# A change to a kernel

A Trainium2 kernel in Tile. Each change is traced through the code before it is run; then its result is given, and at the end why.

## The inputs

The reference program's inputs, by name, type and shape:

~~~text
x: float32 [12500, 64]
src: int32 [212500]
dst: int32 [212500]
edge_attr_64: float32 [212500, 64]
edge_weight1: float32 [212500, 1]
L0_gnn_conv1_Wl: float32 [64, 64]
L0_gnn_conv1_bl: float32 [64]
L0_gnn_conv1_Wr: float32 [64, 64]
L0_gnn_mlp_W1: float32 [64, 64]
L0_gnn_mlp_b1: float32 [64]
L0_gnn_mlp_W2: float32 [64, 64]
L0_gnn_mlp_b2: float32 [64]
L0_gnn_conv2_Wl: float32 [64, 64]
L0_gnn_conv2_bl: float32 [64]
L0_gnn_conv2_Wr: float32 [64, 64]
L1_gnn_u: float32 [16, 64]
L1_gnn_W1: float32 [128, 64]
L1_gnn_b1: float32 [64]
L1_gnn_g1: float32 [64]
L1_gnn_be1: float32 [64]
L1_gnn_W2: float32 [128, 64]
L1_gnn_b2: float32 [64]
L1_gnn_g2: float32 [64]
L1_gnn_be2: float32 [64]
L2_gnn_weight: float32 [64, 64]
L2_gnn_h_bias: float32 [64]
L3_gnn_W: float32 [64, 64]
L3_gnn_b: float32 [64]
~~~

## The kernel

This version passes the check below. Parts that the changes do not touch are left out, as marked.

~~~python
from contextlib import ExitStack
import concourse.bass as bass
import concourse.tile as tile
from concourse import mybir
from concourse._compat import with_exitstack
from concourse.masks import make_identity
F32 = mybir.dt.float32
I32 = mybir.dt.int32
BF16 = mybir.dt.bfloat16
F16 = mybir.dt.float16
AF = mybir.ActivationFunctionType
ALU = mybir.AluOpType
AX = mybir.AxisListType
ET = mybir.EngineType
PSUM = bass.MemoryType.PSUM
P = 128
F = 64
T3 = 3 * F
D = 4
G0 = 480
BIG = 4.0e6
J = 8
CH = P * J
W = 128
EPS = 1e-5
MARGIN = 64
# ... lines 27 to 29 left out
IN_RANGE = "a node index, a flag, or the number of windows between two node indices"
def edge_groups(n_edges):
    out, e = [], 0
    while e < n_edges or len(out) % J:
        n = min(2 * P, n_edges - e)
        assert n % 2 == 0
        out += [(e, n // 2), (e + n // 2, n // 2)]
        e += n
    return out
def static_windows(n_nodes, n_edges):
    last = -(-n_nodes // P) * P - 1
    out = []
    for e, n in edge_groups(n_edges):
        lo = e * n_nodes // n_edges - MARGIN
        hi = (e + n) * n_nodes // n_edges + MARGIN
        lo, hi = min(max(lo, 0), last), min(max(hi, 0), last)
        if n < P:
            hi = last
        out.append((lo // P, hi // P - lo // P + 1))
    return out
class Net:
    def __init__(self, tc, aps, n_edges):
        self.tc, self.nc = tc, tc.nc
        self.x, self.src, self.dst, self.att, self.ea, self.wts, self.wbd, self.cols, self.rows, self.wins, self.edst, self.esrc, self.out = aps
        self.E = n_edges
        self.N = self.x.shape[0]
        self.NB = -(-self.N // P)
        self.NP = self.NB * P
        self.NG = self.src.shape[1]
        self.NCH = self.NG // J
        self.full = self.N // P
        self.tail = self.N - self.full * P
    def constants(self, const):
        nc = self.nc
        NG = self.NG
        self.srci = const.tile([P, NG], I32, name="srci")
        nc.sync.dma_start(self.srci, self.src)
        self.wt = const.tile([F, 11, F], F32, name="wt")
        nc.sync.dma_start(self.wt, self.wts)
        self.wb = const.tile([P, P], F32, name="wb")
        nc.scalar.dma_start(self.wb, self.wbd)
        self.col = const.tile([P, 8], F32, name="col")
        nc.sync.dma_start(self.col, self.cols)
        self.row = const.tile([P, 4, F], F32, name="row")
        nc.scalar.dma_start(self.row, self.rows)
        self.ident = const.tile([P, P], F32, name="ident")
        make_identity(nc, self.ident)
        self.i64 = self.ident[0:F, 0:F]
        self.identb = const.tile([P, P], BF16, name="identb")
        nc.vector.tensor_copy(self.identb, self.ident)
        self.bad = const.tile([P, 4], F32, name="bad")
        nc.vector.memset(self.bad, 0.0)
        iota_i = const.tile([P, 4 * P], I32, name="iota_i")
        nc.gpsimd.iota(iota_i, pattern=[[1, 4 * P]], base=0, channel_multiplier=0)
        self.iota = const.tile([P, 3 * P], F32, name="iota")
        nc.vector.tensor_copy(self.iota, iota_i[:, 0 : 3 * P])
        self.ramp = {}
        for n in (2, 3):
            w = -(-n * P // 6) * 2
            ramp = const.tile([P, 3, w + 2], F16, name=f"ramp{n}")
            for r in range(3):
                nc.vector.tensor_copy(ramp[:, r, 0:w], iota_i[:, r * w : (r + 1) * w])
            self.ramp[n] = ramp[:, :, 0:w]
        self.line = const.tile([P, 4 * P], F16, name="line")
        nc.vector.tensor_copy(self.line, iota_i)
        self.drel = const.tile([P, NG], F32, name="drel")
        self.epst = const.tile([P, 1], F32, name="epst")
        nc.vector.memset(self.epst, EPS)
        self.w1 = const.tile([P, F], F32, name="w1")
        self.w2 = const.tile([P, F], F32, name="w2")
# ... lines 100 to 102 left out
        self.wlr2 = const.tile([F, 2 * F], F32, name="wlr2")
        nc.vector.tensor_copy(self.wlr2, self.wt[:, WL2 : WR2 + 1, :].rearrange("p a f -> p (a f)"))
    def check_windows(self, prep):
        nc = self.nc
        NG = self.NG
        dsti = prep.tile([P, NG], I32, name="dsti")
        nc.scalar.dma_start(dsti, self.dst)
        wn = prep.tile([P, 2, NG], F32, name="wn")
        nc.sync.dma_start(wn, self.wins)
        nc.vector.tensor_copy(self.drel, dsti)
        nc.vector.tensor_tensor(self.drel, self.drel, wn[:, 0, :], ALU.subtract)
        over = prep.tile([P, NG], F32, name="over")
        nc.vector.tensor_tensor(over, self.drel, wn[:, 1, :], ALU.is_ge)
        under = prep.tile([P, NG], F32, name="under")
        nc.vector.tensor_single_scalar(under, self.drel, 0.0, ALU.is_lt)
        nc.vector.tensor_tensor(over, over, under, ALU.max)
        nc.vector.tensor_reduce(self.bad[:, 0:1], over, AX.X, ALU.max)
    def verdict(self, pool, psum):
        nc = self.nc
        part = pool.tile([P, 1], F32, name="part")
        nc.vector.tensor_reduce(part, self.bad, AX.X, ALU.max)
        pt = psum.tile([1, P], F32, name="pt")
        nc.tensor.transpose(pt[0:1, :], part, self.ident)
        worst = pool.tile([1, 1], F32, name="worst")
        nc.vector.tensor_reduce(worst, pt[0:1, :], AX.X, ALU.max)
        badi = pool.tile([1, 1], I32, name="badi")
        nc.vector.tensor_single_scalar(badi, worst, 0.0, ALU.is_gt)
        return self.nc.values_load(
            badi[0:1, 0:1], min_val=0, max_val=1, skip_runtime_bounds_check_because=IN_RANGE
        )
    def row_bias(self, r, nb):
        return self.row[:, r, :][:, None, :].to_broadcast([P, nb, F])
    def affine(self, scale, bias, mean, var, gamma, beta):
        nc = self.nc
        nc.scalar.activation(scale, var, AF.Sqrt, bias=self.epst[0 : scale.shape[0], :])
        nc.vector.reciprocal(scale, scale)
        nc.vector.tensor_tensor(scale, scale, gamma, ALU.mult)
        nc.vector.tensor_tensor(bias, mean, scale, ALU.mult)
        nc.vector.tensor_tensor(bias, beta, bias, ALU.subtract)
    def edge_bn(self, pool, stats, n_stats):
        nc = self.nc
        col = self.col
        mv = pool.tile([P, 2], F32, name="mvh")
        nc.vector.bn_aggr(mv, stats[:, 0:n_stats, :].rearrange("p a b -> p (a b)"))
        mo = pool.tile([P, 2], F32, name="mo")
        nc.sync.dma_start(mo[0:F, :], mv[F:P, :])
        nc.scalar.dma_start(mo[F:P, :], mv[0:F, :])
        half = pool.tile([P, 3], F32, name="half")
        nc.vector.tensor_tensor(half[:, 0:2], mv, mo, ALU.add)
        nc.vector.tensor_single_scalar(half[:, 0:2], half[:, 0:2], 0.5, ALU.mult)
        nc.vector.tensor_tensor(half[:, 2:3], mv[:, 0:1], half[:, 0:1], ALU.subtract)
        nc.vector.tensor_tensor(half[:, 2:3], half[:, 2:3], half[:, 2:3], ALU.mult)
        nc.vector.tensor_tensor(half[:, 1:2], half[:, 1:2], half[:, 2:3], ALU.add)
        sb = pool.tile([P, 2], F32, name="sb")
        self.affine(sb[:, 0:1], sb[:, 1:2], half[:, 0:1], half[:, 1:2], col[:, G1 : G1 + 1], col[:, BE1 : BE1 + 1])
        return sb
    def tail_stats(self, stats, n_stats, h):
        for q in range(J // 2):
            n = edge_groups(self.E)[(self.NCH - 1) * J + 2 * q][1]
            if n:
                self.nc.vector.bn_stats(stats[:, n_stats, :], h[:, q * P : q * P + n])
                n_stats += 1
        return n_stats
def together(main, n_main, side, n_side, start=0):
    made = 0
    for i, _ in enumerate(main):
        want = n_side * max(0, i + 1 - start) // max(1, n_main - start)
        while made < want and next(side, None) is None:
            made += 1
    for _ in side:
        pass
@with_exitstack
def fast(ctx: ExitStack, net: Net):
    tc, nc = net.tc, net.nc
    N, NB, NP, NG, NCH, E = net.N, net.NB, net.NP, net.NG, net.NCH, net.E
    wt, col, ident, i64, row = net.wt, net.col, net.ident, net.i64, net.row
    wins = static_windows(N, E)
    bmax = max(b0 + n - 1 for b0, n in wins[:G0])
    dmin = min(b0 for b0, _ in wins[G0:])
    HB = NB // 2
    assert NB % 2 == 0 and G0 % J == 0 and dmin <= bmax + 1
    keep = ctx.enter_context(tc.tile_pool(name="keep", bufs=1))
    psum = ctx.enter_context(tc.tile_pool(name="psum", bufs=1, space=PSUM))
    dram = ctx.enter_context(tc.tile_pool(name="dram", bufs=1, space=bass.MemoryType.DRAM))
    node = ctx.enter_context(tc.tile_pool(name="node", bufs=3))
    X = keep.tile([P, NB, F], F32, name="X")
# ... lines 189 to 193 left out
    rdeg = keep.tile([P, NB], F32, name="rdeg")
    dinv = keep.tile([P, NB], F32, name="dinv")
    dinv2 = keep.tile([P, NB], F32, name="dinv2")
    t_adj = dram.tile([NB - dmin, P, NB * P], BF16, name="t_adj")
    def split(parts, t, rest):
        hi, mid, lo = parts
        nc.scalar.copy(hi, t)
        nc.vector.tensor_tensor(rest, t, hi, ALU.subtract)
        nc.scalar.copy(mid, rest)
        nc.vector.tensor_tensor(lo, rest, mid, ALU.subtract)
    def thirds(t):
        return [t[..., i * F : (i + 1) * F] for i in range(3)]
    def gather_pass(work, n_groups, message, done, m=T3, close=None, closed=()):
        first, last = {}, {}
        for g, (b0, n) in enumerate(wins[:n_groups]):
            for b in range(b0, b0 + n):
                first.setdefault(b, g)
                last[b] = g
        ps = {}
        msg = None
        for g, (b0, n) in enumerate(wins[:n_groups]):
            c, j = divmod(g, J)
            if j == 0:
                msg = message(c)
            oh = work.tile([P, 3 * P + 6], BF16, name="oh", bufs=8)
            ramp = net.ramp[max(n, 2)]
            nc.vector.tensor_scalar(
                oh[:, 0 : 3 * ramp.shape[2]], ramp, net.drel[:, g : g + 1], None, ALU.is_equal
            )
            for b in range(b0, b0 + n):
                if first[b] == g:
                    ps[b] = psum.tile([P, T3 + 1], F32, name="ps", tag="agg", bufs=3)
                nc.tensor.matmul(
                    ps[b][:, 0:m], oh[:, (b - b0) * P : (b - b0 + 1) * P], msg[:, j, 0:m],
                    start=first[b] == g, stop=last[b] == g and b not in closed,
                )
            for b in range(b0, b0 + n):
                if last[b] == g:
                    if b in closed:
                        close(b, ps[b], False)
                    done(b, ps.pop(b))
            if j == J - 1:
                yield
    def hybrid_pass(work, adj, t, xs, done, loops):
        def close(b, ps, start):
            left = (NB if b >= dmin else 0) + (1 if loops else 0)
            for h in range(2 if b >= dmin else 0):
                at = adj.tile([P, HB, P], BF16, name="at")
# ... lines 242 to 244 left out
                for s in range(HB):
                    left -= 1
                    nc.tensor.matmul(ps[:, 0:T3], at[:, s, :], xs[:, h * HB + s, :], start=start, stop=left == 0)
                    start = False
            if loops:
                nc.tensor.matmul(ps[:, 0:T3], net.identb, xs[:, b, :], start=start, stop=True)
        def dense():
            for b in range(bmax + 1, NB):
                ps = psum.tile([P, T3], F32, name="pd", tag="blk", bufs=2)
                close(b, ps, True)
                done(b, ps)
                yield
        closed = range(0 if loops else dmin, NB)
        sums = gather_pass(work, G0, gathered(work, t), done, close=close, closed=closed)
        together(sums, G0 // J, dense(), NB - 1 - bmax)
    def summed(ps):
        r = node.tile([P, F], F32, name="sum3")
        nc.vector.tensor_reduce(r, ps[:, 0:T3].rearrange("p (t f) -> p f t", t=3), AX.X, ALU.add)
        return r
    def rows_of(table, out, g):
        nc.gpsimd.indirect_dma_start(
            out=out,
            out_offset=None,
            in_=table,
            in_offset=bass.IndirectOffsetOnAxis(ap=net.srci[:, g : g + 1], axis=0),
        )
    def gathered(work, table, m=T3, dtype=BF16):
        def message(c):
            msg = work.tile([P, J, m], dtype, name="msg", tag=f"msg{m}", bufs=4)
            for j in range(J):
                rows_of(table, msg[:, j, :], c * J + j)
            return msg
        return message
    def split_messages(work, t):
        msg = work.tile([P, J, T3], BF16, name="parts", bufs=4)
        rest = work.tile([P, J, F], F32, name="rest", bufs=2)
        split(thirds(msg), t, rest)
        return msg
    def table(name, m=T3, dtype=BF16):
        return dram.tile([NP, m], dtype, name=name)
    def to_table(t, xs, b, r):
        rest = node.tile([P, F], F32, name="nrest")
        split(thirds(xs[:, b, :]), r, rest)
        nc.sync.dma_start(t[b * P : (b + 1) * P, :], xs[:, b, :])
    def layernorm(b):
        st = node.tile([P, 6], F32, name="st")
        mv = node.tile([P, 2], F32, name="mv")
        nc.vector.bn_stats(st, X[:, b, :])
        nc.vector.bn_aggr(mv, st)
        sd = node.tile([P, 1], F32, name="sd")
        nc.scalar.activation(sd, mv[:, 1:2], AF.Sqrt, bias=net.epst)
        nc.vector.reciprocal(sd, sd)
        shift = node.tile([P, 1], F32, name="shift")
        nc.vector.scalar_tensor_tensor(shift, mv[:, 0:1], -1.0, sd, ALU.mult, ALU.mult)
        nc.scalar.activation(X[:, b, :], X[:, b, :], AF.Identity, bias=shift, scale=sd)
    def transposed(t):
        m = t.shape[1]
        pt = psum.tile([P, P], F32, name="pxt", tag="a")
        nc.tensor.transpose(pt[0:m, :], t, ident)
        xt = node.tile([P, P], F32, name="xt")
        nc.scalar.copy(xt[0:m, :], pt[0:m, :])
        return xt[0:m, :]
    def times(b, weight):
        xt = transposed(X[:, b, :])
        pr = psum.tile([P, F], F32, name="pr", tag="c", bufs=2)
        nc.tensor.matmul(pr, xt, weight, start=True, stop=True)
        return pr
    def mean_and_own(b, ps):
        cat = node.tile([P, 2 * F], F32, name="cat")
        nc.scalar.activation(cat[:, 0:F], summed(ps), AF.Copy, scale=rdeg[:, b : b + 1])
        nc.scalar.copy(cat[:, F : 2 * F], X[:, b, :])
        return transposed(cat)
    LQ = 125
    LC = E // LQ
    RW = N // LQ // D
    assert LQ * LC == E and LQ * RW * D == N
    KEYS = NB * D
    W0 = dmin * P // D
    n_win = N // D
    def adjacency(kl):
        key = kl.tile([P, n_win], F32, name="key")
        low = kl.tile([P, n_win], F16, name="low")
        t_keys = dram.tile([2 * E + 2 * P], F32, name="t_keys")
        starts = kl.tile([P, RW], I32, name="starts")
        with tc.tile_pool(name="prep", bufs=1) as prep:
            d = prep.tile([LQ, LC + 1], I32, name="d")
            nc.scalar.dma_start(d, bass.AP(tensor=net.edst.tensor, offset=net.edst.offset, ap=[[LC, LQ], [1, LC + 1]]))
            s = prep.tile([LQ, LC], I32, name="s")
            nc.scalar.dma_start(s, net.esrc.rearrange("(q c) -> q c", c=LC))
            df = prep.tile([LQ, LC + 1], F32, name="df")
            nc.vector.tensor_copy(df, d)
            base = prep.tile([LQ, 1], I32, name="base")
            nc.gpsimd.iota(base, pattern=[[0, 1]], base=RW * D, channel_multiplier=-RW * D)
            basef = prep.tile([LQ, 1], F32, name="basef")
            nc.vector.tensor_copy(basef, base)
            rel = prep.tile([LQ, LC], F16, name="rel")
            nc.vector.tensor_scalar(rel, df[:, 0:LC], basef, None, ALU.add)
            yield
            tmp = prep.tile([LQ, LC], I32, name="tmp")
            nc.vector.tensor_tensor(tmp, df[:, 0:LC], df[:, 1 : LC + 1], ALU.is_gt)
            nc.vector.tensor_reduce(net.bad[0:LQ, 1:2], tmp, AX.X, ALU.max)
            yield
            less = prep.tile([LQ, 3 * RW + 1], F32, name="less")
            junk = prep.tile([LQ, LC], F16, name="junk")
            for k in range(3 * RW + 1):
                nc.vector.tensor_scalar(
                    junk, rel, float(D * k), None, ALU.is_lt, ALU.add, accum_out=less[:, k : k + 1]
                )
                if k % 4 == 3:
                    yield
            off = prep.tile([LQ, 1], F32, name="off")
            nc.vector.tensor_scalar(off, less[:, 3 * RW : 3 * RW + 1], float(LC), None, ALU.is_lt)
            nc.vector.tensor_tensor(net.bad[0:LQ, 2:3], less[:, 0:1], off, ALU.max)
            shifts = prep.tile([P, P + 2], F32, name="shifts")
            nc.vector.memset(shifts, 0.0)
            nc.vector.tensor_copy(shifts[:, 1 : P + 1], ident)
            pst = psum.tile([P, RW + 1], F32, name="pst", tag="a")
# ... lines 362 to 366 left out
            before = prep.tile([LQ, 1], I32, name="before")
            nc.gpsimd.iota(before, pattern=[[0, 1]], base=-LC, channel_multiplier=LC)
            beforef = prep.tile([LQ, 1], F32, name="beforef")
            nc.vector.tensor_copy(beforef, before)
            nc.vector.tensor_single_scalar(beforef, beforef, 0.0, ALU.max)
            st = prep.tile([LQ, RW + 1], F32, name="sts")
            nc.vector.tensor_scalar(st, pst[0:LQ, :], beforef, float(E), ALU.add, ALU.min)
            held = prep.tile([LQ, RW], F32, name="held")
            nc.vector.tensor_tensor(held, st[:, 1 : RW + 1], st[:, 0:RW], ALU.subtract)
            nc.vector.tensor_single_scalar(held, held, float(P), ALU.is_gt)
            nc.vector.tensor_reduce(net.bad[0:LQ, 3:4], held, AX.X, ALU.max)
            nc.vector.tensor_single_scalar(starts[0:LQ, :], st[:, 0:RW], 2.0, ALU.mult)
            yield
            kf = prep.tile([LQ, LC], F32, name="kf")
            pairs = prep.tile([LQ, LC, 2], F32, name="pairs")
            nc.vector.tensor_single_scalar(tmp, d[:, 0:LC], D.bit_length() - 1, ALU.arith_shift_right)
            nc.vector.tensor_single_scalar(kf, tmp, float(KEYS), ALU.mult)
            nc.vector.tensor_single_scalar(tmp, d[:, 0:LC], D - 1, ALU.bitwise_and)
            nc.vector.tensor_tensor(kf, kf, tmp, ALU.add)
            yield
            nc.vector.tensor_single_scalar(tmp, s, P.bit_length() - 1, ALU.arith_shift_right)
            nc.vector.scalar_tensor_tensor(kf, tmp, float(D), kf, ALU.mult, ALU.add)
            nc.vector.tensor_single_scalar(tmp, s, P - 1, ALU.bitwise_and)
            nc.vector.tensor_copy(pairs[:, :, 1], tmp)
            yield
            nc.gpsimd.iota(tmp, pattern=[[1, LC]], base=0, channel_multiplier=LC)
            nc.vector.tensor_scalar(df[:, 0:LC], tmp, float(G0 * P), BIG, ALU.is_lt, ALU.mult)
            nc.vector.tensor_tensor(pairs[:, :, 0], kf, df[:, 0:LC], ALU.add)
            nc.scalar.dma_start(t_keys[0 : 2 * E].rearrange("(q c) -> q c", c=2 * LC), pairs.rearrange("q c t -> q (c t)"))
            none = prep.tile([1, 2 * P], F32, name="none")
# ... lines 397 to 400 left out
        with tc.tile_pool(name="rows", bufs=1) as rows:
            first = rows.tile([LQ, RW], I32, name="first")
            nc.gpsimd.iota(first, pattern=[[KEYS, RW]], base=0, channel_multiplier=KEYS * RW)
            firstf = rows.tile([LQ, RW], F32, name="firstf")
            nc.vector.tensor_copy(firstf, first)
            edges = rows.tile([LQ, RW, P, 2], F32, name="edges")
            for r in range(RW):
                nc.gpsimd.indirect_dma_start(
                    out=edges[:, r, :, :].rearrange("q c t -> q (c t)"),
                    out_offset=None,
                    in_=t_keys.rearrange("(a b) -> a b", b=1),
                    in_offset=bass.IndirectOffsetOnAxis(ap=starts[0:LQ, r : r + 1], axis=0),
# ... lines 413 to 415 left out
            for r in range(RW):
                here = edges[:, r, :, 0]
                nc.vector.tensor_scalar(here, here, firstf[:, r : r + 1], None, ALU.subtract)
                pe = psum.tile([P, 2, P], F32, name="ped", tag="a")
                for i in range(2):
# ... lines 421 to 423 left out
                if r % 5 == 4:
                    yield
        yield "ready"
        with tc.tile_pool(name="build", bufs=1) as build:
            for b in range(dmin, NB):
                w0, w1 = b * P // D, min((b + 1) * P // D, n_win)
                a = build.tile([P, NB, P], BF16, name="a", bufs=2)
                if w1 < (b + 1) * P // D:
                    nc.vector.memset(a[:, :, (w1 - w0) * D : P], 0.0)
                for w in range(w0, w1):
                    i = (w - w0) % J
                    if i == 0:
                        n = min(J, w1 - w)
                        lows = build.tile([P, J, P], BF16, name="lows", bufs=3)
                        nc.vector.tensor_tensor(
                            lows[:, 0:n, :],
                            net.line[:, 0:P][:, None, :].to_broadcast([P, n, P]),
                            low[:, w : w + n][:, :, None].to_broadcast([P, n, P]),
                            ALU.is_equal,
                        )
                    keys = build.tile([P, KEYS], BF16, name="keys", bufs=4)
                    nc.vector.tensor_scalar(keys, net.line[:, 0:KEYS], key[:, w : w + 1], None, ALU.is_equal)
                    pb = psum.tile([P, KEYS], F32, name="pb", tag="blk", bufs=2)
                    nc.tensor.matmul(pb, lows[:, i, :], keys, start=True, stop=True)
# ... lines 448 to 454 left out
    def conv1(b, ps):
        nc.vector.tensor_single_scalar(rdeg[:, b : b + 1], ps[:, T3 : T3 + 1], 1.0, ALU.max)
        nc.vector.reciprocal(rdeg[:, b : b + 1], rdeg[:, b : b + 1])
        nc.vector.tensor_single_scalar(dinv2[:, b : b + 1], ps[:, T3 : T3 + 1], 1.0, ALU.add)
        h = mean_and_own(b, ps)
        for weight, bias, func in ((net.w1, BL1, AF.Relu), (wt[:, M1, :], BM1, AF.Relu), (wt[:, M2, :], BM2, AF.Identity)):
            p1 = psum.tile([F, P], F32, name="p1", tag="c", bufs=2)
            nc.tensor.matmul(p1, weight, h, start=True, stop=True)
            h = node.tile([F, P], F32, name="h1")
            nc.scalar.activation(h, p1, func, bias=col[0:F, bias : bias + 1])
        pr = psum.tile([P, 2 * F], F32, name="pr2", tag="c", bufs=2)
        nc.tensor.matmul(pr, h, net.wlr2, start=True, stop=True)
        to_table(t_h, xs, b, pr[:, 0:F])
        nc.vector.tensor_tensor(X[:, b, :], X[:, b, :], pr[:, F : 2 * F], ALU.add)
        nc.vector.tensor_tensor(X[:, b, :], X[:, b, :], row[:, RL2, :], ALU.add)
    t_x = table("t_x", T3 + 2)
    t_h = table("t_h")
    with tc.tile_pool(name="xs0", bufs=1) as xp:
        xs = xp.tile([P, NB, T3], BF16, name="xs")
        with tc.tile_pool(name="work0", bufs=1) as work, tc.tile_pool(name="kl", bufs=1) as kl:
            with tc.tile_pool(name="wins", bufs=1) as prep:
                net.check_windows(prep)
                XC = J
                for b0 in range(0, NB, XC):
                    nb = min(XC, NB - b0)
                    parts = prep.tile([P, XC, T3 + 2], BF16, name="xparts", bufs=2)
                    rest = prep.tile([P, XC, F], F32, name="xrest", bufs=2)
                    split(thirds(parts[:, 0:nb, :]), X[:, b0 : b0 + nb, :], rest[:, 0:nb, :])
                    nc.vector.memset(parts[:, 0:nb, T3 : T3 + 2], 1.0)
                    nc.sync.dma_start(t_x[b0 * P : (b0 + nb) * P, :].rearrange("(b p) f -> p b f", p=P), parts[:, 0:nb, :])
            made = adjacency(kl)
            sums = gather_pass(work, NG, gathered(work, t_x, T3 + 2), conv1, m=T3 + 1)
            ahead = 0
            for step in made:
                if step == "ready":
                    break
                if next(sums, 0) is None:
                    ahead += 1
            together(sums, NCH - ahead, made, n_build)
        nc.scalar.activation(dinv, dinv2, AF.Sqrt)
        nc.vector.reciprocal(dinv, dinv)
        nc.vector.reciprocal(dinv2, dinv2)
        t_y = table("t_y", F, F32)
        def conv2(b, ps):
            nc.vector.scalar_tensor_tensor(X[:, b, :], summed(ps), rdeg[:, b : b + 1], X[:, b, :], ALU.mult, ALU.add)
            layernorm(b)
            pr = times(b, wt[:, W1A, :])
            yr = node.tile([P, F], F32, name="yr")
            nc.vector.tensor_tensor(yr, pr, row[:, R1, :], ALU.add)
            nc.sync.dma_start(t_y[b * P : (b + 1) * P, :], yr)
        with tc.tile_pool(name="work1", bufs=1) as work, tc.tile_pool(name="adj1", bufs=3) as adj:
            hybrid_pass(work, adj, t_h, xs, conv2, False)
    HC = J // 2 * P
    t_e = dram.tile([NCH, P, HC], F32, name="t_e")
    t_a = table("t_a", F, F32)
    with tc.tile_pool(name="keep1", bufs=1) as keep1, tc.tile_pool(name="work2", bufs=2) as work:
        hT = keep1.tile([F, NP], F32, name="hT")
        stats = keep1.tile([P, NCH + J // 2, 6], F32, name="stats")
        n_stats = 0
        message = gathered(work, t_y, F, F32)
        for c in range(NCH):
            ec = work.tile([P, HC], F32, name="ec", bufs=3)
            nc.sync.dma_start(ec, net.ea[c])
            msg = message(c)
            pe = psum.tile([P, HC], F32, name="pe", tag="c", bufs=2)
            for q in range(J // 2):
                at = slice(q * P, (q + 1) * P)
                both = msg[:, 2 * q : 2 * q + 2, :].rearrange("p s f -> p (s f)")
                nc.tensor.matmul(pe[:, at], net.wb, ec[:, at], start=True, stop=False)
                nc.tensor.matmul(pe[:, at], both, ident, start=False, stop=True)
            h = work.tile([P, HC], F32, name="h", bufs=3)
            nc.scalar.copy(h, pe)
            nc.scalar.dma_start(t_e[c], h)
            if c < NCH - 1:
                nc.vector.bn_stats(stats[:, n_stats, :], h)
                n_stats += 1
            else:
                n_stats = net.tail_stats(stats, n_stats, h)
        sb = net.edge_bn(keep1, stats, n_stats)
        def silu_message(c):
            h = work.tile([P, HC], F32, name="h", bufs=3)
            nc.sync.dma_start(h, t_e[c])
            s = work.tile([P, HC], F32, name="s")
            nc.scalar.activation(s, h, AF.Sigmoid, bias=sb[:, 1:2], scale=sb[:, 0:1])
            z = work.tile([P, HC], F32, name="z")
            nc.vector.tensor_scalar(z, h, sb[:, 0:1], sb[:, 1:2], ALU.mult, ALU.add)
            nc.vector.tensor_tensor(z, z, s, ALU.mult)
            pm = psum.tile([P, HC], F32, name="pm", tag="blk", bufs=2)
            for q in range(J // 2):
                nc.tensor.transpose(pm[:, q * P : (q + 1) * P], z[:, q * P : (q + 1) * P], ident)
            return split_messages(work, pm.rearrange("p (j f) -> p j f", j=J))
        nst = keep1.tile([F, NB, 6], F32, name="nst")
        def update(b, ps):
            ct = mean_and_own(b, ps)
            ph = psum.tile([F, P], F32, name="ph", tag="c", bufs=2)
            nc.tensor.matmul(ph, net.w2, ct, start=True, stop=True)
            at = slice(b * P, (b + 1) * P)
            nc.scalar.activation(hT[:, at], ph, AF.Identity, bias=col[0:F, B2 : B2 + 1])
            nc.vector.bn_stats(nst[:, b, :], hT[:, b * P : min(b * P + P, N)])
        for _ in gather_pass(work, NG, silu_message, update):
            pass
        nmv = keep1.tile([F, 2], F32, name="nmv")
        nc.vector.bn_aggr(nmv, nst.rearrange("p a b -> p (a b)"))
        nsb = keep1.tile([F, 2], F32, name="nsb")
        net.affine(nsb[:, 0:1], nsb[:, 1:2], nmv[:, 0:1], nmv[:, 1:2], col[0:F, G2 : G2 + 1], col[0:F, BE2 : BE2 + 1])
        for b0 in range(0, NB, 4):
            nb = min(4, NB - b0)
            n = nb * P
            at = slice(b0 * P, b0 * P + n)
            s = work.tile([F, 4 * P], F32, name="ns", tag="wide", bufs=4)
            nc.scalar.activation(s[:, 0:n], hT[:, at], AF.Sigmoid, bias=nsb[:, 1:2], scale=nsb[:, 0:1])
            z = work.tile([F, 4 * P], F32, name="nz", tag="wide", bufs=4)
            nc.vector.tensor_scalar(z[:, 0:n], hT[:, at], nsb[:, 0:1], nsb[:, 1:2], ALU.mult, ALU.add)
            nc.vector.tensor_tensor(z[:, 0:n], z[:, 0:n], s[:, 0:n], ALU.mult)
            pz = psum.tile([P, 4, F], F32, name="pz", tag="agg", bufs=3)
            for i in range(nb):
# ... lines 571 to 573 left out
            st = node.tile([P, 4, 6], F32, name="st4", bufs=2)
            mv = node.tile([P, 4, 2], F32, name="mv4", bufs=2)
# ... lines 576 to 578 left out
            sd = node.tile([P, 4], F32, name="sd4", bufs=2)
            nc.scalar.activation(sd[:, 0:nb], mv[:, 0:nb, 1], AF.Sqrt, bias=net.epst)
            nc.vector.reciprocal(sd[:, 0:nb], sd[:, 0:nb])
            for i in range(nb):
                nc.vector.tensor_scalar(
                    X[:, b0 + i, :], X[:, b0 + i, :], mv[:, i, 0:1], sd[:, i : i + 1], ALU.subtract, ALU.mult
                )
            pt = psum.tile([F, 4 * P], F32, name="px4", tag="blk", bufs=2)
            for i in range(nb):
                nc.tensor.transpose(pt[:, i * P : (i + 1) * P], X[:, b0 + i, :], ident)
            xt = work.tile([F, 4 * P], F32, name="xt4", tag="wide", bufs=4)
            nc.scalar.copy(xt[:, 0:n], pt[:, 0:n])
            pr = psum.tile([P, 4, F], F32, name="pr4", tag="c", bufs=2)
            for i in range(nb):
                nc.tensor.matmul(pr[:, i, :], xt[:, i * P : (i + 1) * P], wt[:, WG2, :], start=True, stop=True)
            ar = work.tile([P, 4, F], F32, name="ar")
# ... lines 595 to 597 left out
    with tc.tile_pool(name="xs3", bufs=2) as xp:
        xs = xp.tile([P, NB, T3], BF16, name="xs")
        def weighted_sum(b, ps):
            nc.vector.tensor_tensor(X[:, b, :], X[:, b, :], summed(ps), ALU.add)
            layernorm(b)
            pr = times(b, wt[:, WG3, :])
            gr = node.tile([P, F], F32, name="gr")
            nc.vector.tensor_scalar(gr, pr, dinv[:, b : b + 1], None, ALU.mult)
            to_table(t_g, xs, b, gr)
        with tc.tile_pool(name="work3", bufs=1) as work:
            attf = work.tile([P, NG], F32, name="attf")
            nc.scalar.dma_start(attf, net.att)
            a_rows = gathered(work, t_a, F, F32)
            def weighted(c):
                msg = a_rows(c)
                by = attf[:, c * J : (c + 1) * J][:, :, None].to_broadcast([P, J, F])
                nc.vector.tensor_tensor(msg, msg, by, ALU.mult)
                return split_messages(work, msg)
            for _ in gather_pass(work, NG, weighted, weighted_sum):
                pass
        with tc.tile_pool(name="work4", bufs=1) as work, tc.tile_pool(name="adj4", bufs=3) as adj:
            for hop in range(3):
                final = hop == 2
                t_next = None if final else table(f"t_g{hop + 1}")
                xs_next = None if final else xp.tile([P, NB, T3], BF16, name="xs")
                def hopped(b, ps, final=final, t_next=t_next, xs_next=xs_next):
                    total = summed(ps)
                    if not final:
                        gr = node.tile([P, F], F32, name="gr")
                        nc.scalar.activation(gr, total, AF.Copy, scale=dinv2[:, b : b + 1])
                        to_table(t_next, xs_next, b, gr)
                        return
                    xb = X[:, b, :]
                    nc.vector.scalar_tensor_tensor(xb, total, dinv[:, b : b + 1], xb, ALU.mult, ALU.add)
                    nc.vector.tensor_tensor(xb, xb, row[:, RG3, :], ALU.add)
                    layernorm(b)
# ... lines 634 to 638 left out
def general(ctx: ExitStack, net: Net):
    tc, nc = net.tc, net.nc
    N, NB, NP, NG, NCH, E = net.N, net.NB, net.NP, net.NG, net.NCH, net.E
    wt, col, ident, i64, iota = net.wt, net.col, net.ident, net.i64, net.iota
    full, tail = net.full, net.tail
    groups = [(b, min(4, NB - b)) for b in range(0, NB, 4)]
    keep = ctx.enter_context(tc.tile_pool(name="gkeep", bufs=1))
    psum = ctx.enter_context(tc.tile_pool(name="gpsum", bufs=2, space=PSUM))
    dram = ctx.enter_context(tc.tile_pool(name="gdram", bufs=1, space=bass.MemoryType.DRAM))
    attf = keep.tile([P, NG], F32, name="gattf")
    nc.scalar.dma_start(attf, net.att)
    X = keep.tile([P, NB, F], F32, name="gX")
# ... lines 651 to 654 left out
    G = keep.tile([P, NB, F], F32, name="gG")
    aggT = keep.tile([F + 1, NP + W], F32, name="aggT")
    dinv = keep.tile([P, NB], F32, name="gdinv")
    dinv2 = keep.tile([P, NB], F32, name="gdinv2")
    pick = keep.tile([F + 1, F], F32, name="pick")
    nc.vector.memset(pick, 0.0)
    nc.vector.memset(pick[F : F + 1, :], 1.0)
    drel = keep.tile([P, NG], F32, name="gdrel")
    d3 = drel.rearrange("p (c j) -> p c j", j=J)
    lo = keep.tile([P, NCH], F32, name="lo")
    nspan = keep.tile([P, NCH], F32, name="nspan")
    with tc.tile_pool(name="gprep", bufs=1) as prep:
        dsti = prep.tile([P, NG], I32, name="gdsti")
        nc.scalar.dma_start(dsti, net.dst)
        nc.vector.tensor_copy(drel, dsti)
        for op, res in ((ALU.min, lo), (ALU.max, nspan)):
            part = prep.tile([P, NCH], F32, name="gpart", bufs=2)
            nc.vector.tensor_reduce(part, d3, AX.X, op)
            for c0 in range(0, NCH, P):
                n = min(P, NCH - c0)
                pt = psum.tile([P, P], F32, name="gpt", tag="a")
                nc.tensor.transpose(pt[0:n, :], part[:, c0 : c0 + n], ident)
                m1 = prep.tile([P, 1], F32, name="m1", bufs=2)
                nc.vector.tensor_reduce(m1[0:n, :], pt[0:n, :], AX.X, op)
                pb = psum.tile([P, P], F32, name="gpb", tag="b")
                nc.tensor.transpose(pb[:, 0:n], m1[0:n, :].to_broadcast([n, P]), ident[0:n, 0:n])
                nc.vector.tensor_copy(res[:, c0 : c0 + n], pb[:, 0:n])
    nc.vector.tensor_tensor(d3, d3, lo[:, :, None].to_broadcast([P, NCH, J]), ALU.subtract)
    nc.vector.tensor_tensor(nspan, nspan, lo, ALU.subtract)
    win = keep.tile([1, NCH], I32, name="win")
    nc.vector.tensor_copy(win, lo[0:1, :])
    count = keep.tile([1, NCH], I32, name="count")
    nc.vector.tensor_copy(count, nspan[0:1, :])
    nc.vector.tensor_single_scalar(count, count, W.bit_length() - 1, ALU.arith_shift_right)
    nc.vector.tensor_scalar(count, count, 1.0, None, ALU.add)
    work = ctx.enter_context(tc.tile_pool(name="gwork", bufs=1))
    node = ctx.enter_context(tc.tile_pool(name="gnode", bufs=2))
    def segment_sum(message, m=F, weighted=False):
        nc.vector.memset(aggT[0:m, :], 0.0)
        with tc.For_i(0, NCH, 1) as c:
# ... lines 695 to 699 left out
            pos = work.tile([1, 1], I32, name="pos")
            nc.vector.tensor_copy(pos, win[0:1, bass.ds(c, 1)])
            idx = work.tile([P, J], I32, name="idx")
            nc.vector.tensor_copy(idx, net.srci[:, here])
            rel = work.tile([P, J], F32, name="rel")
            nc.vector.tensor_copy(rel, drel[:, here])
            wgt = None
            if weighted:
                wgt = work.tile([P, J], F32, name="wgt")
                nc.vector.tensor_copy(wgt, attf[:, here])
            msg = work.tile([P, J, m], F32, name="gmsg", tag="gmsg")
            message(c, idx, msg)
            with tc.For_i(0, n_win, 1):
                oh = work.tile([P, J, W], F32, name="goh")
                for j in range(J):
                    if weighted:
                        nc.vector.tensor_scalar(
                            oh[:, j, :], iota[:, 0:W], rel[:, j : j + 1], wgt[:, j : j + 1], ALU.is_equal, ALU.mult
                        )
                    else:
                        nc.vector.tensor_scalar(oh[:, j, :], iota[:, 0:W], rel[:, j : j + 1], None, ALU.is_equal)
                pa = psum.tile([F + 1, W], F32, name="pa", tag="agg")
                for j in range(J):
                    nc.tensor.matmul(pa[0:m, :], msg[:, j, 0:m], oh[:, j, :], start=j == 0, stop=j == J - 1)
                at = nc.values_load(
                    pos, [ET.DVE], min_val=0, max_val=N, skip_runtime_bounds_check_because=IN_RANGE
                )
                acc = aggT[0:m, bass.ds(at, W)]
                nc.vector.tensor_tensor(acc, acc, pa[0:m, :], ALU.add)
                nc.vector.tensor_scalar(rel, rel, float(-W), None, ALU.add)
                nc.vector.tensor_scalar(pos, pos, float(W), None, ALU.add)
    def gathered(table, m=F):
        def message(c, idx, msg):
            if m > F:
                nc.vector.memset(msg[:, :, F:m], 1.0)
            for j in range(J):
                nc.gpsimd.indirect_dma_start(
                    out=msg[:, j, 0:F],
                    out_offset=None,
                    in_=table,
                    in_offset=bass.IndirectOffsetOnAxis(ap=idx[:, j : j + 1], axis=0),
                )
        return message
    def table(name):
        return dram.tile([NP, F], F32, name=name)
    def to_table(t, b0, nb, r):
        nc.sync.dma_start(t[b0 * P : (b0 + nb) * P, :].rearrange("(b p) f -> p b f", p=P), r)
    def x_transposed(b0, nb):
        pt = psum.tile([F, 4 * P], F32, name="gpxt", tag="a")
        for i in range(nb):
            nc.tensor.transpose(pt[:, i * P : (i + 1) * P], X[:, b0 + i, :], ident)
        xt = node.tile([F, 4 * P], F32, name="gxt")
        nc.scalar.copy(xt[:, 0 : nb * P], pt[:, 0 : nb * P])
        return xt
    def mean_transposed(b0, nb):
        n = nb * P
        at = slice(b0 * P, b0 * P + n)
        pd = psum.tile([F, 4 * P], F32, name="pd", tag="a")
        nc.tensor.matmul(pd[:, 0:n], pick, aggT[:, at], start=True, stop=True)
        rd = node.tile([F, 4 * P], F32, name="rd")
        nc.vector.tensor_single_scalar(rd[:, 0:n], pd[:, 0:n], 1.0, ALU.max)
        nc.vector.reciprocal(rd[:, 0:n], rd[:, 0:n])
        nc.vector.tensor_tensor(rd[:, 0:n], rd[:, 0:n], aggT[0:F, at], ALU.mult)
        return rd
    def to_rows(t, nb, weight):
        pr = psum.tile([P, 4, F], F32, name="gpr", tag="b")
        for i in range(nb):
            nc.tensor.matmul(pr[:, i, :], t[:, i * P : (i + 1) * P], weight, start=True, stop=True)
        return pr[:, 0:nb, :]
    def layernorm(b0, nb):
        st = node.tile([P, 4, 6], F32, name="gst")
        mv = node.tile([P, 4, 2], F32, name="gmv")
# ... lines 772 to 774 left out
        sd = node.tile([P, 4], F32, name="gsd")
        nc.scalar.activation(sd[:, 0:nb], mv[:, 0:nb, 1], AF.Sqrt, bias=net.epst)
        nc.vector.reciprocal(sd[:, 0:nb], sd[:, 0:nb])
        for i in range(nb):
# ... lines 779 to 782 left out
    pdeg = psum.tile([P, NB], F32, name="pdeg", tag="b")
# ... lines 784 to 790 left out
    for b0, nb in groups:
# ... lines 792 to 794 left out
        p1 = psum.tile([F, 4 * P], F32, name="gp1", tag="c")
        nc.tensor.matmul(p1[:, 0:n], wt[:, WR1, :], xt[:, 0:n], start=True, stop=False)
        nc.tensor.matmul(p1[:, 0:n], wt[:, WL1, :], mean[:, 0:n], start=False, stop=True)
        h = node.tile([F, 4 * P], F32, name="gh1", tag="t", bufs=3)
        nc.scalar.activation(h[:, 0:n], p1[:, 0:n], AF.Relu, bias=col[0:F, BL1 : BL1 + 1])
        for weight, bias, func in ((M1, BM1, AF.Relu), (M2, BM2, AF.Identity)):
            p2 = psum.tile([F, 4 * P], F32, name="gp2", tag="c")
            nc.tensor.matmul(p2[:, 0:n], wt[:, weight, :], h[:, 0:n], start=True, stop=True)
            h = node.tile([F, 4 * P], F32, name="gh2", tag="t", bufs=3)
            nc.scalar.activation(h[:, 0:n], p2[:, 0:n], func, bias=col[0:F, bias : bias + 1])
        hr = node.tile([P, 4, F], F32, name="ghr", tag="r")
# ... lines 806 to 812 left out
    for b0, nb in groups:
# ... lines 814 to 818 left out
        yr = node.tile([P, 4, F], F32, name="gyr", tag="r")
        nc.vector.tensor_tensor(yr[:, 0:nb, :], to_rows(xt, nb, wt[:, W1A, :]), net.row_bias(R1, nb), ALU.add)
        to_table(t_y, b0, nb, yr[:, 0:nb, :])
    HC = J // 2 * P
    t_e = dram.tile([NCH, P, HC], F32, name="gt_e")
    stats = keep.tile([P, NCH + J // 2, 6], F32, name="gstats")
    message = gathered(t_y)
    def edges(c):
        ec = work.tile([P, HC], F32, name="gec")
        h = work.tile([P, HC], F32, name="gh")
        idx = work.tile([P, J], I32, name="gidx")
        msg = work.tile([P, J, F], F32, name="gmsg2", tag="gmsg")
# ... lines 831 to 835 left out
        pe = psum.tile([P, HC], F32, name="gpe", tag="c")
# ... lines 837 to 848 left out
    sb = net.edge_bn(keep, stats, n_stats)
    def silu_message(c, idx, msg):
        h = work.tile([P, HC], F32, name="gh")
        nc.sync.dma_start(h, t_e[bass.ds(c, 1)].rearrange("a p n -> (a p) n"))
        s = work.tile([P, HC], F32, name="gs")
        nc.scalar.activation(s, h, AF.Sigmoid, bias=sb[:, 1:2], scale=sb[:, 0:1])
        z = work.tile([P, HC], F32, name="gz")
        nc.vector.tensor_scalar(z, h, sb[:, 0:1], sb[:, 1:2], ALU.mult, ALU.add)
        nc.vector.tensor_tensor(z, z, s, ALU.mult)
        pm = psum.tile([P, HC], F32, name="gpm", tag="c")
        for q in range(J // 2):
            nc.tensor.transpose(pm[:, q * P : (q + 1) * P], z[:, q * P : (q + 1) * P], ident)
        nc.scalar.copy(msg.rearrange("p j f -> p (j f)"), pm)
    segment_sum(silu_message)
    nst = keep.tile([F, len(groups), 6], F32, name="gnst")
    for g, (b0, nb) in enumerate(groups):
# ... lines 865 to 867 left out
        ph = psum.tile([F, 4 * P], F32, name="gph", tag="c")
# ... lines 869 to 873 left out
    nmv = keep.tile([F, 2], F32, name="gnmv")
    nc.vector.bn_aggr(nmv, nst.rearrange("p a b -> p (a b)"))
    nsb = keep.tile([F, 2], F32, name="gnsb")
    net.affine(nsb[:, 0:1], nsb[:, 1:2], nmv[:, 0:1], nmv[:, 1:2], col[0:F, G2 : G2 + 1], col[0:F, BE2 : BE2 + 1])
    t_a = table("gt_a")
    for b0, nb in groups:
        n = nb * P
        at = slice(b0 * P, b0 * P + n)
        s = node.tile([F, 4 * P], F32, name="gns", tag="t", bufs=3)
        nc.scalar.activation(s[:, 0:n], aggT[0:F, at], AF.Sigmoid, bias=nsb[:, 1:2], scale=nsb[:, 0:1])
        z = node.tile([F, 4 * P], F32, name="gnz", tag="t", bufs=3)
# ... lines 885 to 890 left out
        ar = node.tile([P, 4, F], F32, name="gar", tag="r")
# ... lines 892 to 894 left out
    def scaled(r, b0, nb, by):
        gb = G[:, b0 : b0 + nb, :]
        nc.vector.tensor_tensor(gb, r, by[:, b0 : b0 + nb][:, :, None].to_broadcast([P, nb, F]), ALU.mult)
        return gb
# ... lines 899 to 928 left out
def kernel_body(ctx: ExitStack, tc: tile.TileContext, aps, n_edges: int):
    nc = tc.nc
    net = Net(tc, aps, n_edges)
    const = ctx.enter_context(tc.tile_pool(name="const", bufs=1))
    net.constants(const)
    fast(net)
    with tc.tile_pool(name="check", bufs=1) as pool, tc.tile_pool(name="cpsum", bufs=1, space=PSUM) as psum:
        bad = net.verdict(pool, psum)
    with tc.If(bad > 0):
        general(net)
def kernel(**inputs):
# ... lines 940 to 943 left out
    N = a["x"].shape[0]
    E = a["src"].shape[0]
    NG = len(edge_groups(E))
    NCH = NG // J
    slot = np.concatenate([g * P + np.arange(n) for g, (_, n) in enumerate(edge_groups(E))])
    def by_group(v, fill):
        padded = np.full(NG * P, fill, v.dtype)
        padded[slot] = v.reshape(-1)
        return np.ascontiguousarray(padded.reshape(NG, P).T)
# ... lines 953 to 972 left out
    wins = np.array(static_windows(N, E), np.float32).T * P
# ... lines 974 to 989 left out
    args = [
        nc.dram_tensor(k, v.shape, mybir.dt.from_np(v.dtype), kind="ExternalInput").ap()
        for k, v in arrays.items()
    ]
    out = nc.dram_tensor("out_0", (N, F), F32, kind="ExternalOutput").ap()
# ... lines 995 to 999 left out
~~~

## The check

Each version is built for the chip and then run in the instruction-level simulator with its race detector on. The run must end, and the outputs must be finite and agree with the reference within bounds. A version can fail by a data race, a semaphore race, a deadlock, NaN or inf, wrong values, a read of memory that it has not written, or a refusal by the build. The simulator fills memory that was never written with NaN and refuses most reads of bytes that still belong to an earlier tile. Tile gives a tile its slot at its first write; tiles of one tag take their slots in the order in which the code first writes them, while other ready work may be reordered; a deadlock over slots is found when the kernel is built.

## Change 1, to the kernel above

~~~diff
--- before.py
+++ after.py
@@ -203,7 +203,14 @@
         nc.vector.tensor_tensor(lo, rest, mid, ALU.subtract)
     def thirds(t):
         return [t[..., i * F : (i + 1) * F] for i in range(3)]
-    def gather_pass(work, n_groups, message, done, m=T3, close=None, closed=()):
+    OW = 3 * P + 6
+    def ramp_of(*groups):
+        return net.ramp[max(2, *(wins[g][1] for g in groups))]
+    def one_hot(oh, g, ramp):
+        nc.vector.tensor_scalar(oh[:, 0 : 3 * ramp.shape[2]], ramp, net.drel[:, g : g + 1], None, ALU.is_equal)
+    def chunk_width(c):
+        return 3 * ramp_of(*range(c * J, (c + 1) * J)).shape[2]
+    def gather_pass(work, n_groups, message, done, m=T3, close=None, closed=(), ready=None):
         first, last = {}, {}
         for g, (b0, n) in enumerate(wins[:n_groups]):
             for b in range(b0, b0 + n):
@@ -215,11 +222,13 @@
             c, j = divmod(g, J)
             if j == 0:
                 msg = message(c)
-            oh = work.tile([P, 3 * P + 6], BF16, name="oh", bufs=8)
-            ramp = net.ramp[max(n, 2)]
-            nc.vector.tensor_scalar(
-                oh[:, 0 : 3 * ramp.shape[2]], ramp, net.drel[:, g : g + 1], None, ALU.is_equal
-            )
+            if ready is None:
+                oh = work.tile([P, OW], BF16, name="oh", bufs=8)
+                one_hot(oh, g, ramp_of(g))
+            else:
+                if j == 0:
+                    ohs = ready(c)
+                oh = ohs[:, j, :]
             for b in range(b0, b0 + n):
                 if first[b] == g:
                     ps[b] = psum.tile([P, T3 + 1], F32, name="ps", tag="agg", bufs=3)
@@ -512,7 +521,13 @@
         stats = keep1.tile([P, NCH + J // 2, 6], F32, name="stats")
         n_stats = 0
         message = gathered(work, t_y, F, F32)
+        t_oh = dram.tile([NCH, P, J * OW], BF16, name="t_oh")
         for c in range(NCH):
+            width = chunk_width(c)
+            ohs = work.tile([P, J * OW], BF16, name="ohs", bufs=3)
+            for j in range(J):
+                one_hot(ohs[:, j * width : (j + 1) * width], c * J + j, net.ramp[2 if width < OW else 3])
+            nc.scalar.dma_start(t_oh[c, :, 0 : J * width], ohs[:, 0 : J * width])
             ec = work.tile([P, HC], F32, name="ec", bufs=3)
             nc.sync.dma_start(ec, net.ea[c])
             msg = message(c)
@@ -534,11 +549,8 @@
         def silu_message(c):
             h = work.tile([P, HC], F32, name="h", bufs=3)
             nc.sync.dma_start(h, t_e[c])
-            s = work.tile([P, HC], F32, name="s")
-            nc.scalar.activation(s, h, AF.Sigmoid, bias=sb[:, 1:2], scale=sb[:, 0:1])
             z = work.tile([P, HC], F32, name="z")
-            nc.vector.tensor_scalar(z, h, sb[:, 0:1], sb[:, 1:2], ALU.mult, ALU.add)
-            nc.vector.tensor_tensor(z, z, s, ALU.mult)
+            nc.scalar.activation(z, h, AF.Silu, bias=sb[:, 1:2], scale=sb[:, 0:1])
             pm = psum.tile([P, HC], F32, name="pm", tag="blk", bufs=2)
             for q in range(J // 2):
                 nc.tensor.transpose(pm[:, q * P : (q + 1) * P], z[:, q * P : (q + 1) * P], ident)
@@ -551,7 +563,12 @@
             at = slice(b * P, (b + 1) * P)
             nc.scalar.activation(hT[:, at], ph, AF.Identity, bias=col[0:F, B2 : B2 + 1])
             nc.vector.bn_stats(nst[:, b, :], hT[:, b * P : min(b * P + P, N)])
-        for _ in gather_pass(work, NG, silu_message, update):
+        def one_hots(c):
+            width = chunk_width(c)
+            ohs = work.tile([P, J * OW], BF16, name="ohs", bufs=3)
+            nc.scalar.dma_start(ohs[:, 0 : J * width], t_oh[c, :, 0 : J * width])
+            return ohs[:, 0 : J * width].rearrange("p (j w) -> p j w", j=J)
+        for _ in gather_pass(work, NG, silu_message, update, ready=one_hots):
             pass
         nmv = keep1.tile([F, 2], F32, name="nmv")
         nc.vector.bn_aggr(nmv, nst.rearrange("p a b -> p (a b)"))
~~~

### Trace

1. Hunks in order.
 - Hunk 1: adds `OW = 3 * P + 6` = 390, `ramp_of`, `one_hot` and `chunk_width`, and gives `gather_pass` a parameter `ready`. It touches `net.ramp` and `net.drel`.
 - Hunk 2: with `ready is None`, `oh` is built as before (tag "oh", 8 slots). Otherwise `ohs = ready(c)` runs once per chunk and `oh = ohs[:, j, :]`.
 - Hunk 3: a DRAM tile `t_oh` [NCH, P, 3120] BF16. In the edge loop, an SBUF tile `ohs` [P, 3120] BF16, 3 slots in pool "work2", eight `one_hot` calls and one store on the scalar queue.
 - Hunk 4: Sigmoid, affine and product become one `AF.Silu` activation into `z`; tag "s" goes.
 - Hunk 5: `one_hots(c)` loads `t_oh[c]` into `ohs` and returns a [P, 8, width] view, passed as `ready`.

2. Ramp sizes. `w = -(-n * P // 6) * 2`. For n = 2, 256/6 rounds up to 43, so w = 86. For n = 3, 384/6 = 64, so w = 128. The stored view is `ramp[:, :, 0:w]`, so the two extra columns of each row are not in it. `3 * ramp.shape[2]` is 258 or 384. These are the only two values `chunk_width` can return.

3. Hunk 1 in the unchanged callers. `one_hot(oh, g, ramp_of(g))` with one group gives `max(2, n)`, the same ramp as before, and the same output slice `oh[:, 0:3*w]`. `max(2, *(...))` with one or eight values is well formed. The conv1, conv2, weighted and hop passes keep their bytes. Closed.

4. Does the producer choose the ramp that `chunk_width` implies? The line is `net.ramp[2 if width < OW else 3]`. With width = 258: 258 < 390, ramp 2, correct. With width = 384: 384 < 390 is also true, so ramp 2 again. The `else 3` arm would need width >= 390, and step 2 gives no such width. So in a chunk of width 384, each `one_hot` receives the slice `ohs[:, j*384 : (j+1)*384]` and writes `oh[:, 0:258]` of it.
 For j = 0 the columns written are 0..257, and 258..383 are not. For j = 3 they are 1152..1409, and 1410..1535 are not. For j = 7 they are 2688..2945, and 2946..3071 are not. That leaves 8 * 126 = 1008 columns of 3072 without a writer in this tile.

5. Is there a chunk of width 384 at all? It needs a group with three windows. For full groups away from the clamps, `lo = e*N//E - 64` and `hi = (e+128)*N//E + 64`. The next group starts at e + 128, so its lo' equals hi - 128. Take the group in which lo crosses a multiple of 128: lo < 128(k+1) <= lo'. Then hi = lo' + 128 >= 128(k+2), while lo // 128 = k, so `hi // P - lo // P + 1` is at least 3.
 As an example, with 16 edges per node a group advances 8 nodes: lo = 120 gives hi = 256, so windows 0, 1 and 2. The crossing happens once per block of 128 nodes, for any ratio N/E small enough to keep lo' within the next block. The passing code also keeps a ramp for 3. N is a multiple of 500 by `LQ * RW * D == N`, and NB is even, so there are several blocks and several such chunks. N and E do not alter this.

6. Who reads the unwritten columns? `nc.scalar.dma_start(t_oh[c, :, 0 : J * width], ohs[:, 0 : J * width])` with width 384 reads columns 0..3071 of `ohs`, including 258..383. No memset of `ohs` stands before it. The only writers of this tile are the eight `one_hot` calls, so the first wide chunk's store reads bytes nobody wrote under that tile.
 What do those bytes hold? Pool "work2" opens after "work1", "adj1" and "xs0" have closed, so a slot may lie over their bytes. From the fourth chunk on, a slot also held an earlier `ohs`. Either they belong to an earlier tile, and the read is refused, or they were never written and hold NaN. Both are a read without a write, at the DMA itself.

7. Downstream, if that read were let through: `one_hots` loads the same width, and `oh[:, (b - b0) * P : ...]` for the third window takes columns 256..383, where 258..383 are those bytes. The matmul into `ps[b]` would take in garbage. This comes later than step 6.

8. Consumer width and slices: `ohs[:, 0 : J * width].rearrange("p (j w) -> p j w", j=J)` gives [P, 8, width], and j indexes the same offset j*width that the producer used. A two-window group needs columns 0..255 <= 258. For narrow chunks, load and store cover 2064 columns, all written. Closed.

9. DRAM order on `t_oh`: the store of chunk c and its load are both on the scalar queue. The Trainium skill says that two DMAs on one queue are not ordered in their data; the completion semaphore orders them. Tile tracks `t_oh` as a tile and makes that wait, as for `t_e`. No race is printed here.

10. Slots: `ohs` has one tag and 3 buffers. Each use ends at its store, or at the last matmul of its chunk. In the second loop `ready(c)` follows `message(c)` and nothing holds more than one chunk's `ohs`, so no cycle over slots appears.

11. Space: `ohs` takes 6240 B * 3 = 18720 B. Gone from this pool are `oh`, 780 B * 8 = 6240 B, and `s`, 2048 B * 2 = 4096 B. Net growth is near 8.4 KB per partition. The printed "work2" tiles come to some 50 KB, and X and hT cost 256 and 512 B per block of nodes, with NB at most 128 because `net.line[:, 0:KEYS]` has 512 columns. A refusal for space is unlikely.

12. Silu: `nc.scalar.activation(z, h, AF.Silu, bias, scale)` computes silu(scale*h + bias), the same quantity as the removed product. The Trainium skill, on ScalarE activation LUTs, lists Silu among the functions. `z`, bias and scale are F32 in SBUF with [P, 1] pointers, all legal. Accuracy cannot be settled from the text, but it comes after step 6.

13. Weighing: the store of a wide chunk reads 126 unwritten columns in each eighth of the tile, on every schedule, in the edge loop, before silu is used. Wrong values or NaN downstream rank behind it, because the read comes first. The forecast is a refused read of unwritten or stale bytes, caused by `width < OW` being true for 384.

Verdict before the run: it reads memory that it has not written, or goes out of bounds (chance of passing: 3 in 100).

### Result

The version read memory that it had not written, or went out of bounds.

~~~text
RuntimeError: Attempt to read data for sbuf tensor ohs_41125 (id: 6638) accessed memory that's potentially conflicting with
  - at_40888 (line 250, id: 6616)
  - ohs_40975 (line 527, id: 6626)
~~~

## Trying a fix

Step 6, resting on step 4, found this: `ohs_41125` is the wide chunk's tile read by the store, and `at_40888` and line 527's `ohs_40975` are earlier tiles. Repair: take the ramp from `ramp_of` over the chunk's groups, as `chunk_width` does; no other printed line repeats the slip.

~~~diff
--- before.py
+++ after.py
@@ -527,5 +527,5 @@
             ohs = work.tile([P, J * OW], BF16, name="ohs", bufs=3)
             for j in range(J):
-                one_hot(ohs[:, j * width : (j + 1) * width], c * J + j, net.ramp[2 if width < OW else 3])
+                one_hot(ohs[:, j * width : (j + 1) * width], c * J + j, ramp_of(*range(c * J, (c + 1) * J)))
             nc.scalar.dma_start(t_oh[c, :, 0 : J * width], ohs[:, 0 : J * width])
             ec = work.tile([P, HC], F32, name="ec", bufs=3)
~~~

Width and ramp now come from the same call, so the eight writes cover 8 * 258 = 2064 or 8 * 384 = 3072 columns, exactly what the store reads and the later load fetches. No tile grows, so the space total is unchanged. What the first fault may have hidden is the `AF.Silu` activation, whose support and accuracy in the check have not yet been shown, and the reload of `t_oh`. Passing is likely. Chance of passing: 87 in 100.

The patched version passed the check.

The pass confirms that the missing columns were the fault and that `AF.Silu` stays within this check's bounds; it proves nothing of a chip, where the patched version was not run. The patch cures the fault and gives up nothing. "Width and ramp now come from the same call" is false: `chunk_width(c)` and the patched line each call `ramp_of`, with the same groups.

## Why change 1 failed

The rule that decides, from the check, is that most reads of bytes that still belong to an earlier tile are refused. Before the change, each `oh` took its ramp from its own group's `n`, and the matmul read `n * P` columns of it, all written. A chip would be harmed as well (not run): stale values would reach the matmul.

The trace in hindsight. The forecast of the trace was right. Step 4 decided it, step 5 derived that three-window groups exist, and step 6 foresaw both kinds of earlier owner: a closed pool's tile and "an earlier `ohs`".

Step 11 has a false count: "The printed "work2" tiles come to some 50 KB". With `ohs` they come to 69,920 bytes; 51,200 is the sum without it. The growth of 8384 bytes, counted without padding, is right.

The pass of the patched version, which keeps `AF.Silu`, the `t_oh` round trip and the three `ohs` slots, settles the doubts on accuracy, DRAM order, slots and space for this check.

To carry over. When a change chooses a table by comparing a computed width with a constant, work out every value the width can take and which arm each value selects. Then compare the columns written with the columns that the following DMA reads.
